# A change to a kernel

A Trainium2 kernel in raw Bass. Each change is traced through the code before it is run; then its result is given, and at the end why.

## The inputs

The reference program's inputs, by name, type and shape:

~~~text
x: float32 [3125, 64]
src: int32 [100000]
dst: int32 [100000]
edge_attr_64: float32 [100000, 64]
L0_gnn_Wq: float32 [64, 256]
L0_gnn_Wk: float32 [64, 256]
L0_gnn_Wv: float32 [64, 256]
L0_gnn_Wo: float32 [256, 64]
L0_gnn_gamma: float32 [64]
L0_gnn_beta: float32 [64]
L1_gnn_W0: float32 [3, 64, 64]
L1_gnn_b0: float32 [64]
L1_gnn_W1: float32 [3, 64, 64]
L1_gnn_b1: float32 [64]
L2_gnn_W1: float32 [64, 128]
L2_gnn_b1: float32 [128]
L2_gnn_ln_g: float32 [128]
L2_gnn_ln_b: float32 [128]
L2_gnn_W2: float32 [128, 64]
L2_gnn_b2: float32 [64]
L2_gnn_eps: float32 [1]
L3_gnn_fc_w: float32 [64, 64]
L3_gnn_attn_w: float32 [1, 128]
~~~

## The kernel

This version passes the check below. Parts that the changes do not touch are left out, as marked.

~~~python
from contextlib import ExitStack
import numpy as np
import concourse.bass as bass
import concourse.mybir as mybir
F32 = mybir.dt.float32
BF16 = mybir.dt.bfloat16
I32 = mybir.dt.int32
I16 = mybir.dt.int16
ALU = mybir.AluOpType
ACT = mybir.ActivationFunctionType
AX = mybir.AxisListType
P = 128
N = 3125
D = 64
E = 100000
H = 4
NB = -(-N // P)
# ... lines 18 to 20 left out
T = 8
# ... lines 22 to 38 left out
assert P * IC > G * MAXWIN + Q and G * GE == E and KEYS <= 1024 and IC % IQ == 0 and 3 * IC <= 512
assert max(OFF) + SUB <= W and OFF[-1] <= PAD and LASTB >= N + PAD and W <= NPW - LASTB
# ... lines 41 to 57 left out
assert C2 * CE == E and TC * TP == CE and P * IC2 >= C2 * MAXWIN2 + 4 and OVB * ROW % ZL == 0
# ... lines 59 to 61 left out
class Last:
    def __init__(self, R):
        at = NB * SP3 * D // 2 + 60
        assert at >= 2460
# ... lines 66 to 80 left out
        assert at <= NPW
# ... lines 82 to 84 left out
    def did(self, ins):
        ins.then_inc(self.sem, 1)
        self.n += 1
        return self.n
    def settle(self, step=None):
        self.eng.wait_ge(self.sem, self.base + (step or self.n))
    def step(self, ins):
        self.did(ins)
        self.settle()
def over(ap, shape):
    return ap.unsqueeze(2).to_broadcast(shape)
# ... lines 96 to 111 left out
def bring_edges(S, sp, i, s):
    g = sp.value_load(S.items[bass.ds(i, 1), 0:1], min_val=0, max_val=G - 1)
    sp.dma_start(S.spot[:, s, :], S.items[bass.ds(i, 1), :].to_broadcast([P, 2])).then_inc(S.brought[s], 16)
# ... lines 115 to 126 left out
def front(nc, I, S, sb, sem):
# ... lines 128 to 151 left out
    assert at[0] <= end_of_fields
# ... lines 153 to 164 left out
    rampI, ramp = take(NB, I32), take(NB)[0:TP, :]
# ... lines 166 to 189 left out
    assert at[0] <= NB * NP, at[0]
# ... lines 191 to 202 left out
    S.clears = 1 + NB
    upto = lambda b: LATE + b * (C2 - LATE) // NB
    with nc.Block() as block:
        @block.sync
        def _(sp):
# ... lines 208 to 222 left out
            sp.dma_start(S.zrow.unsqueeze(0), zrow[0:1, 0:ROW]).then_inc(q["stored"], 16)
# ... lines 224 to 233 left out
        def _(g):
# ... lines 235 to 243 left out
            g.iota(rampI, pattern=[[1, NB]], base=0, channel_multiplier=0).then_inc(q["consta"], 1)
# ... lines 245 to 276 left out
        def _(v):
# ... lines 278 to 290 left out
            own.did(v.tensor_copy(S.identb[:, :], S.ident[:, :]))
            v.wait_ge(q["consta"], 2)
            own.did(v.tensor_copy(ramp, rampI[0:TP, :]))
            own.step(v.tensor_tensor(stri, tri, S.ident[:, :], ALU.subtract))
            own.step(v.tensor_copy(strib, stri))
            def hot(c):
                v.tensor_tensor(oh[:, c % 2, :, :], over(hi[:, c * TC:(c + 1) * TC], [TP, TC, NB]),
                                ramp.unsqueeze(1).to_broadcast([TP, TC, NB]), ALU.is_equal).then_inc(q["oh"], 1)
# ... lines 299 to 327 left out
            v.tensor_tensor(edges[0:TP, :, 1, :], edges[0:TP, :, 0, :], offI[0:TP, :].unsqueeze(1).to_broadcast([TP, G, T]),
# ... lines 329 to 335 left out
            own.step(v.tensor_tensor(spans[0:G, :, :], lims[0:G, :, :], offs[0:G, :].unsqueeze(1).to_broadcast([G, 2, T]), ALU.subtract))
# ... lines 337 to 361 left out
            def reaches():
# ... lines 363 to 370 left out
                v.tensor_copy(nwB[0:C2, :], gm[0:C2, 4:5].to_broadcast([C2, P])).then_inc(q["nw"], 1)
            def firsts():
# ... lines 373 to 376 left out
                v.tensor_copy(dB[0:C2, :], gm[0:C2, 6:7].to_broadcast([C2, P])).then_inc(q["nw"], 1)
            def items2():
# ... lines 379 to 388 left out
                own.step(v.tensor_tensor(past, over(ifl, full), ends[:, 0:C2].unsqueeze(1).to_broadcast(full), ALU.is_ge))
                own.did(v.tensor_reduce(gi, past, AX.X, ALU.add))
                own.step(v.tensor_tensor(moved, past, jumps[:, 0:C2].unsqueeze(1).to_broadcast(full), ALU.mult))
# ... lines 392 to 448 left out
        def _(act):
            def clear(c0, c1):
                act.dma_start(S.sorted[c0 * SLOTS:c1 * SLOTS, :].rearrange("(c p r) w -> p c (r w)", p=P, r=SLOTS // P),
                              zrow.unsqueeze(1).to_broadcast([P, c1 - c0, ZL])).then_inc(S.cleared, 16)
# ... lines 453 to 503 left out
        def _(pe):
            def count(c):
# ... lines 506 to 508 left out
                for t in range(TC - 1):
                    mm = pe.matmul(S.bank[s][0:TP, (t + 1) * NB:TC * NB], onesb[0:TP, 0:TP],
                                   oh[:, s, t, :].unsqueeze(1).to_broadcast([TP, TC - 1 - t, NB]),
# ... lines 512 to 595 left out
def attend(nc, I, S, sb, sem):
# ... lines 597 to 599 left out
    lo = sb("lo", [P, 2, T, P], BF16)
# ... lines 601 to 613 left out
    q = {n: sem("a_" + n) for n in (
        "rwin0", "rwin1", "zero", "spot_free",
        "lo", "squares", "lo_free", "hot", "hot_free", "turned", "moved", "scores", "scores_free", "soft", "expo", "ao", "ao_free", "carrier",
# ... lines 617 to 622 left out
    assert OFF[0] == 0 and all(OFF[t + 1] <= OFF[t] + SUB for t in range(T - 1)) and W // 2 < SEEN < W and OFF[FIRST[1]] <= W // 2
    assert T * H * SUB == 512 and 2 * D == P and Q % 2 == 0
# ... lines 625 to 628 left out
    with nc.Block() as block:
        @block.sync
        def _(sp):
            n = quads_of(sp)
            def begin(i, s):
                sp.wait_ge(q["spot_free"], i + 1)
                sp.wait_ge(q["lo"], i + 1)
# ... lines 636 to 647 left out
            sp.dma_start(S.sorted[bass.ds(r + OVB, P), :], S.zrow[0:ROW].unsqueeze(0).to_broadcast([P, ROW])).then_inc(S.tail, 16)
# ... lines 649 to 675 left out
        def _(v):
# ... lines 677 to 692 left out
            with v.Fori(0, quads_of(v)) as j:
                for s in range(Q):
# ... lines 695 to 711 left out
                    own.step(v.tensor_tensor(at[0:TP, :, :], S.ramp[0:TP, 0:SUB].unsqueeze(1).to_broadcast([TP, T, SUB]),
                                             over(near[0:TP, 1, :], [TP, T, SUB]), ALU.is_equal))
                    v.wait_ge(q["scores"], i + 2)
                    for r in range(2):
                        v.tensor_tensor(prod[0:TP, r:T:2, :, :], scores_at(odd, r).rearrange("p (u h w) -> p u h w", u=HT, h=H),
                                        at[0:TP, r:T:2, :].unsqueeze(2).to_broadcast([TP, HT, H, SUB]), ALU.mult).then_inc(q["scores_free"], 1)
# ... lines 718 to 735 left out
                    v.tensor_tensor(AO[0:TP, :, :, :], at[0:TP, :, :].unsqueeze(2).to_broadcast(four),
                                    a4.unsqueeze(3).to_broadcast(four), ALU.mult).then_inc(q["ao"], 1)
# ... lines 738 to 746 left out
                    assert own.n == STEPS + 2 * odd, (own.n, s)
# ... lines 748 to 752 left out
        def _(act):
            act.sem_inc(q["u_free"], 1)
            act.sem_inc(q["moved"], 2)
            act.sem_inc(q["lo"], Q)
# ... lines 757 to 762 left out
            nc.scalar.activation(S.Apad[:, third1:third2].bitcast(F32), blank[:, 0:1].to_broadcast([P, (third2 - third1) // 2]), ACT.Copy
# ... lines 764 to 769 left out
            def rows(n, s, seen):
                act.wait_ge(landed[s], seen)
                act.wait_ge(q["lo_free"], n + 1)
                for t in range(T):
                    op = nc.scalar.activation(lo[0:TP, s % 2, t, :], S.ramp[0:TP, 0:P], ACT.Square, bias=edges[0:TP, s, 3, t:t + 1])
                op.then_inc(q["squares"], 1)
                act.wait_ge(q["squares"], n + 1)
                nc.scalar.activation(lo[0:TP, s % 2, :, :], lo[0:TP, s % 2, :, :], ACT.Relu, bias=ones[0:TP, :], scale=-1.0).then_inc(q["lo"], 1)
# ... lines 778 to 795 left out
        def _(pe):
# ... lines 797 to 831 left out
            with pe.Fori(0, n) as j:
                for s in range(Q):
# ... lines 834 to 838 left out
                    pe.wait_ge(q["scores_free"], 2 * i + 2)
                    pe.wait_ge(q["moved"], i + 3)
                    for t in range(T):
                        rows = slice(t % 2 * D, t % 2 * D + D)
                        mm = pe.matmul(scores_at(odd, t % 2)[:, t // 2 * H * SUB:(t // 2 + 1) * H * SUB], hT[rows, t // 2, :],
                                       rwin[rows, odd, :, OFF[t]:OFF[t] + SUB], start=True, stop=True, skip_group_check=True)
                    mm.then_inc(q["scores"], 1)
                    if s < Q - 1:
                        turn(i + 1, s + 1, j)
                    weigh(i, (s - 1) % Q)
                    pe.wait_ge(q["lo"], i + Q + 1)
                    pe.wait_ge(q["count_free"], 2 * i + 2)
                    for t in range(T):
                        pe.wait_ge(q["hot"], T * i + t + 1)
                        k0, k1 = OFF[t] * NB, OFF[t] * NB + SK
                        for k in range(2):
                            c0, c1 = max(k0, k * HK), min(k1, (k + 1) * HK)
                            if c0 < c1:
                                at0 = 2048 + 512 * k - k * HK
                                mm = pe.matmul(S.ps[:, at0 + c0:at0 + c1], lo[0:TP, odd, t, :], hot[0:TP, t, c0 - k0:c1 - k0],
                                               start=(t == FIRST[k]), stop=False, skip_group_check=True)
                        mm.then_inc(q["hot_free"], 1)
                    pe.wait_ge(q["hot_free"], T * i + 2 * T)
                    pe.sem_inc(q["lo_free"], 1)
                    pe.sem_inc(q["counted"], 1)
                    if odd:
                        project(pair, 2)
            weigh(n * Q, Q - 1)
            project(n * (Q // 2), 1)
def split3(nc, own, src, parts):
    v = nc.vector
    own.step(v.tensor_copy(parts[:, :, 0, :], src))
    own.step(v.tensor_tensor(src, src, parts[:, :, 0, :], ALU.subtract))
    own.step(v.tensor_copy(parts[:, :, 1, :], src))
    own.step(v.tensor_tensor(parts[:, :, 2, :], src, parts[:, :, 1, :], ALU.subtract))
TAKE = 2
AHEAD = 2
def take_back(S, sp, r, rows):
    counts = S.A.rearrange("p (b k n) -> p b k n", b=NB, k=2)
    sp.dma_start(counts[:, r:r + rows], S.counts[r:r + rows].rearrange("b k p n -> p b k n")).then_inc(S.back[r // TAKE], 16)
def spread(nc, I, S, sb, sem):
    f3 = [P, NB, D]
    flat = "p b f -> p (b f)"
    work = sb("w_work", [P, 6784], F32)
    view = lambda a, b: work[:, a:b]
    T0, T1, X = (view(k * NB * D, (k + 1) * NB * D).rearrange("p (b f) -> p b f", f=D) for k in range(3))
    T2 = X
    XT = view(5600, 5600 + 2 * P)[0:D, :].rearrange("p (s c) -> p s c", s=2)
    turnedY = view(5856, 5856 + 5 * D).rearrange("p (m f) -> p m f", m=5)
    fresh = view(6176, 6176 + 5 * D).rearrange("p (m f) -> p m f", m=5)
    offdiag = view(6176, 6176 + P // 2).bitcast(BF16)
    pieces = (S.R[:, 0:NB * SP3 * D // 2].bitcast(BF16), view(3200, 3200 + NB * SP3 * D // 2).bitcast(BF16))
    parts = S.R[:, 0:NB * SP3 * D // 2].bitcast(BF16).rearrange("p (b s f) -> p b s f", b=NB, s=SP3)
    dinv = sb("t_dinv", [P, 3, NB], F32)
    eps = sb("t_eps", [P, 1], F32)
    diag = view(5600, 5600 + P)
    L = S.L
    st = sb("t_st", [P, 4, NB], F32)[:, :, :]
    deg = sb("t_deg", [P, 4, NB], F32)
    gam = sb("t_gam", [P, 2, D], F32)
    ones = sb("t_ones", [P, 1], BF16)
    red = sb("c_red", [P, 2, D], F32)
    Wc = sb("c_w", [D, 2, 3, D], F32)
    bias = sb("c_b", [P, 2, D], F32)
    zeros = sb("c_zeros", [P, SP3 * D], BF16)
    UN = 5
    assert NB % UN == 0
    load, to = S.load, S.to
    GROUPS = ((0, 7), (7, 13), (13, 19), (19, NB))
    GN = len(GROUPS)
    GB = max(z - a for a, z in GROUPS)
    WIDE = GB * P
    size = lambda n: GROUPS[n % GN][1] - GROUPS[n % GN][0]
    cols_of = lambda n: slice(*GROUPS[n % GN])
    es = view(0, 2 * NB * ROW).rearrange("p (s b c) -> p s b c", s=2, b=NB)
    msg = view(4000, 4000 + 2 * GB * D).rearrange("p (s b f) -> p s b f", s=2, b=GB)
    lo = view(4896, 4896 + WIDE).bitcast(BF16).rearrange("p (s b w) -> p s b w", s=2, b=GB)
    ohg = view(5792, 5792 + SP3 * D // 2).bitcast(BF16)
    oslo = view(5888, 5888 + NB).bitcast(BF16)[:, 0:NB]
    ramp1 = view(5920, 5920 + P)
    ramp1b = view(6048, 6048 + P // 2).bitcast(BF16)
    hi128 = view(6112, 6112 + NB)
    ge0, ok = (view(6140 + 2 * NB * k, 6140 + 2 * NB * (k + 1)).rearrange("p (s b) -> p s b", s=2) for k in range(2))
    slo = view(6240, 6240 + NB).bitcast(BF16).rearrange("p (s b) -> p s b", s=2)
    oes = view(6700, 6700 + ROW)
    omsg = view(6444, 6444 + D)
    spot = view(6510, 6514).bitcast(I32).rearrange("p (s c) -> p s c", s=2)
    oidx = view(6514, 6518).bitcast(I32)
    ohT = S.R[:, 0:WIDE].bitcast(BF16).rearrange("p (s w) -> p s w", s=2)
    hw = S.R[:, 896:896 + SP3 * D].bitcast(BF16).rearrange("p (s k f) -> p s k f", s=2, k=SP3)
    dl = S.R[:, 1088:1088 + NB].bitcast(BF16).rearrange("p (s b) -> p s b", s=2)
    rampI = view(6522, 6522 + P).bitcast(I32)
    hiI = view(6650, 6650 + NB).bitcast(I32)
    left = S.R[:, 1116:1116 + 2 * GB * D].rearrange("p (s b f) -> p s b f", s=2, b=GB)
    low = S.R[:, 1116 + 2 * GB * D:1116 + 3 * GB * D].bitcast(BF16).rearrange("p (s b f) -> p s b f", s=2, b=GB)
    upper = lambda t: t.bitcast(BF16).rearrange("p s b (f u) -> p s b f u", u=2)[:, :, :, :, 1]
    mp = (upper(msg), upper(left), low)
# ... lines 936 to 941 stand in the diff
    qc = {n: sem("c_" + n) for n in ("w", "ready", "var", "root", "x", "xdone", "hdone", "h", "tail", "stored", "zeros")}
    props = [{n: sem(f"c_{n}{k}") for n in ("prod", "free", "own", "sum") if (n, k) != ("sum", 1)} for k in range(4)]
    cl = {n: sem("k_" + n) for n in ("tp", "xt", "y", "t", "y1", "yfree", "hi", "r", "mid", "lo", "out", "wd")}
    qr = {n: sem("r_" + n) for n in ("ready", "carrier", "pace")}
    qm = {n: sem("m_" + n) for n in (
        "es0", "es1", "hw0", "hw1", "spot0", "spot1", "const", "consti", "own", "own2", "dl", "bc", "oht", "hg", "x", "hi", "rem", "low", "lo",
        "sc", "seeded", "oes", "oidx", "ohg", "ob", "ob_free", "omsg", "o_free")}
    spans = [S.bank[k][:, 0:WIDE // 2].bitcast(BF16) for k in range(2)]
    assert 5 * 2 * NB + 25 <= 6444 and 1116 + GB * SP3 * D <= 2460 and 4896 + WIDE <= 5792
    groups = [(i, j, min(4, i - j)) for i in range(1, NB) for j in range(0, i, 4)]
    KEPT = (0, 2, 5, 10, 15, 20, NB)
    kept = [sem(f"t_kept{k}") for k in range(len(KEPT) - 1)]
    STAGE = (1, 4, 7)
    counts = S.A.rearrange("p (b k n) -> p b k n", b=NB, k=2)
    AFTER = 16
    LEAD = 3
    PACED = (0, 1, 3, 4, 6)
    FEW = 2
    RUNS = HALF // RUN
    ACC = 2048
    acc = S.ps[:, ACC:ACC + NB * D].rearrange("p (b f) -> p b f", f=D)
    def block_at(r, c):
        return S.A[:, r * NP + c * P:r * NP + (c + 1) * P]
    def pairs_of(eng):
        return eng.value_load(S.ovn[0:1, 6:7], min_val=1, max_val=-(-(C2 * MAXWIN2 + 1) // 2))
    def rest_of(eng):
        return eng.value_load(S.ovn[0:1, 1:2], min_val=1, max_val=-(-E // P))
    with nc.Block() as block:
        @block.sync
        def _(sp):
            sp.dma_start(T0, S.h0.rearrange("(b p) f -> p b f", p=P)).then_inc(q["h"], 16)
            def both(c):
                for hf in range(2):
                    for r in range(RUNS):
                        sp.wait_ge(S.sc[hf][r], c * (16 * RUN) + 16 * RUN)
                    sp.sem_inc(qr["ready"], 1)
                    bring_half(nc, I, S, sp, c + 1, hf)
            sp.sem_inc(qr["ready"], 2)
            for c in range(1, FEW):
                both(c)
            sp.wait_ge(q["pads"], 1)
            sp.dma_start(X[:, 0:NB - 1, :], I["x"][0:(NB - 1) * P, :].rearrange("(b p) f -> p b f", p=P)).then_inc(q["x"], 16)
            sp.dma_start(X[0:LAST, NB - 1, :], I["x"][(NB - 1) * P:N, :]).then_inc(q["x"], 16)
            sp.dma_start(gam[:, 0, :], I["L0_gnn_gamma"].unsqueeze(0).to_broadcast([P, D])).then_inc(q["gam"], 16)
            sp.dma_start(gam[:, 1, :], I["L0_gnn_beta"].unsqueeze(0).to_broadcast([P, D])).then_inc(q["gam"], 16)
            for k, (w, b) in enumerate(((I["L1_gnn_W0"], I["L1_gnn_b0"]), (I["L1_gnn_W1"], I["L1_gnn_b1"]))):
                sp.dma_start(Wc[:, k, :, :], w.rearrange("k i o -> i k o")).then_inc(qc["w"], 16)
                sp.dma_start(bias[:, k, :], b.unsqueeze(0).to_broadcast([P, D])).then_inc(qc["w"], 16)
            sp.dma_start(eps[:, :], I["L2_gnn_eps"].unsqueeze(0).to_broadcast([P, 1])).then_inc(q["gam"], 16)
            with sp.Fori(FEW, AFTER) as c:
                both(c)
            sp.wait_ge(q["turned"], 1)
            sp.dma_start(L.W1[0:D, :], I["L2_gnn_W1"]).then_inc(qc["tail"], 16)
            sp.dma_start(L.W1[D:D + 1, :], I["L2_gnn_b1"].unsqueeze(0)).then_inc(qc["tail"], 16)
            sp.dma_start(L.W2, I["L2_gnn_W2"]).then_inc(qc["tail"], 16)
            sp.dma_start(L.b2, I["L2_gnn_b2"].unsqueeze(0).to_broadcast([P, D])).then_inc(qc["tail"], 16)
            sp.dma_start(L.fc, I["L3_gnn_fc_w"]).then_inc(qc["tail"], 16)
            with nc.allow_non_contiguous_dma(reason="three columns of up to 128 values, once"):
                sp.dma_start(L.att, I["L3_gnn_attn_w"].rearrange("o (k c) -> c (o k)", k=2)).then_inc(qc["tail"], 16)
                sp.dma_start(L.g, I["L2_gnn_ln_g"].unsqueeze(1)).then_inc(qc["tail"], 16)
                sp.dma_start(L.b, I["L2_gnn_ln_b"].unsqueeze(1)).then_inc(qc["tail"], 16)
            with sp.Fori(AFTER, C2 - 1) as c:
                both(c)
            for hf in range(2):
                for r in range(RUNS):
                    sp.wait_ge(S.sc[hf][r], C2 * 16 * RUN)
                sp.sem_inc(qr["ready"], 1)
            rest = rest_of(sp)
            with sp.Fori(0, rest) as k:
                sp.wait_ge(qm["o_free"], k + 1)
                sp.dma_start(oes, S.sorted[bass.ds(k * P + OVB, P), :]).then_inc(qm["oes"], 16)
            sp.wait_ge(qm["ohg"], rest * 16)
            sp.wait_ge(props[3]["prod"], NB)
            for r in range(AHEAD):
                take_back(S, sp, r * TAKE, TAKE)
        @block.gpsimd
        def _(g):
            nc.clear_and_free_semaphores(S.done)
            g.iota(rampI, pattern=[[1, P]], base=1, channel_multiplier=0).then_inc(qm["consti"], 1)
# ... lines 1021 to 1046 left out
        def _(pe):
# ... lines 1048 to 1057 left out
            for n, (i, j, c) in enumerate(groups):
# ... lines 1059 to 1066 left out
                for m in range(c):
                    mm = pe.matmul(S.bank[n % 3 * 2][:, m * P:(m + 1) * P], block_at(i, j + m), S.identb[:, :], start=True, stop=True)
                if n % 7 == 6:
                    mm.then_inc(qr["pace"], 1)
                for m in range(c):
                    mm = pe.matmul(S.bank[n % 3 * 2 + 1][:, m * P:(m + 1) * P], block_at(j + m, i), S.identb[:, :], start=True, stop=True)
# ... lines 1073 to 1075 left out
            for n in range(7):
                for b in range(4 * n, min(4 * n + 4, NB)):
                    if b % 4 == 0 and n >= 6:
                        pe.wait_ge(q["one"], n - 5)
                    mm = pe.matmul(S.bank[n % 6][:, (b % 4) * P:(b % 4 + 1) * P], S.A[:, b * (NP + P):b * (NP + P) + P],
                                   S.identb[:, :], start=True, stop=True)
# ... lines 1082 to 1086 left out
                    pe.wait_ge(q["rowc"], 1)
                for j in range(NB):
                    mm = pe.matmul(S.bank[n % 6][0:1, 0:w], ones[:, :], S.A[:, j * NP + 512 * n:j * NP + 512 * n + w],
                                   start=(j == 0), stop=(j == NB - 1))
                    if j == NB // 2:
                        mm.then_inc(qr["pace"], 1)
                mm.then_inc(q["row"], 1)
            pe.wait_ge(q["rowc"], 7)
            for b in range(NB):
                mm = pe.transpose(S.bank[7][:, b:b + 1], S.hpT[0:1, b * P:(b + 1) * P], S.ident[0:1, 0:1])
                if b in (8, 16):
                    mm.then_inc(qr["pace"], 4)
            mm.then_inc(q["turned"], 1)
            pe.wait_ge(qc["ready"], 1)
            pe.wait_ge(cl["wd"], 1)
            for b in range(NB + 1):
                if b < NB:
                    if b >= 2:
                        pe.wait_ge(cl["xt"], b - 1)
                    pe.transpose(S.bank[4 + b % 2][0:D, 0:P], T0[:, b, :], S.ident[:, :]).then_inc(cl["tp"], 1)
                if b >= 1:
                    c = b - 1
                    pe.wait_ge(cl["xt"], c + 1)
                    if c >= 2:
                        pe.wait_ge(cl["yfree"], c - 1)
                    pe.matmul(S.bank[6 + c % 2][:, 0:3 * D], XT[:, c % 2, :], Wc[:, 0, :, :].rearrange("p k o -> p (k o)"),
                              start=True, stop=True).then_inc(cl["y"], 1)
            def turn_block(b, m):
                pe.wait_ge(cl["out"], b + 1)
                pe.wait_ge(cl["xt"], b + NB)
                pe.sem_inc(qr["carrier"], 1)
                pe.transpose(S.bank[5][0:D, 0:P], fresh[:, m, :], S.ident[:, :]).then_inc(cl["tp"], 1)
            def weigh_block(b, m):
                pe.wait_ge(cl["xt"], b + NB + 1)
                pe.wait_ge(cl["yfree"], b + NB)
                pe.matmul(S.bank[6 + m % 2][:, 0:3 * D], XT[:, m % 2, :], Wc[:, 1, :, :].rearrange("p k o -> p (k o)"),
                          start=True, stop=True).then_inc(cl["y"], 1)
            def block_of(k, i, m, linear):
                p = props[k]
                part = pieces[k % 2]
                pe.wait_ge(p["free"], i * UN + m + 1)
                for j in range(NB):
                    if m == 0 and (j == 0 or j > 20):
                        pe.wait_ge(cl["lo"], NB * k + (21 if j == 0 else j + 1))
                    if linear and j == 8:
                        turn_block(i * UN + (m - 1), (m - 1) % UN)
                    if linear and j == 17:
                        weigh_block(i * UN + (m - 1), (m - 1) % UN)
                    mm = pe.matmul(S.bank[m][:, 0:SP3 * D], block_at(j, i * UN + m),
                                   part[:, j * SP3 * D:(j + 1) * SP3 * D], start=(j == 0), stop=(j == NB - 1))
                    if j == NB // 2 and (i * UN + m) % 2 == 1:
                        mm.then_inc(qr["pace"], 1)
                mm.then_inc(p["prod"], 1)
            for k in range(4):
                if k == 1:
                    for m in range(UN):
                        block_of(k, 0, m, m >= 1)
                    for i in range(1, NB // UN):
                        for m in range(UN):
                            block_of(k, i, m, True)
                    turn_block(NB - 1, UN - 1)
                    weigh_block(NB - 1, UN - 1)
                else:
                    for i in range(NB // UN):
                        for m in range(UN):
                            block_of(k, i, m, False)
            pe.sem_inc(qm["sc"], 2)
            pe.wait_ge(qc["h"], 2)
            for n in range(4):
                w = min(512, NB * D - 512 * n)
                mm = pe.matmul(S.bank[4 + n][:, 0:w], diag, T0.rearrange(flat)[:, 512 * n:512 * n + w], start=True, stop=False,
                               skip_group_check=True)
                if n < 3:
                    mm.then_inc(qr["pace"], 1)
            mm.then_inc(qm["seeded"], 1)
            pe.wait_ge(qm["dl"], 1)
            for n in range(2):
                for b in range(size(n)):
# ... lines 1165 to 1170 stand in the diff
                for d in range(SP3):
                    mm = pe.matmul(S.bank[2][:, b * D:(b + 1) * D], ohT[:, 0, b * P:(b + 1) * P], hw[:, 0, d, :],
                                   start=(d == 0), stop=(d == SP3 - 1))
            mm.then_inc(qm["hg"], 1)
            with pe.Fori(0, pairs_of(pe)) as jj:
                for s in range(2):
                    i = jj * 2 + s
                    def broadcast(n):
                        k, s1 = n % 2, (s + n // GN) % 2
                        if n == GN:
                            pe.wait_ge(qm["dl"], i + 2)
                        for b in range(size(n)):
                            c = GROUPS[n % GN][0] + b
                            mm = pe.transpose(spans[k][:, b * P:(b + 1) * P], dl[:, s1, c:c + 1].to_broadcast([P, P]),
                                              S.identb[:, :])
                            if b == 0 and s * GN + n - 2 in PACED:
                                mm.then_inc(qr["pace"], 1)
                        mm.then_inc(qm["bc"], 1)
                    def gather(n):
                        k, s1 = n % 2, (s + n // GN) % 2
                        if n == GN:
                            pe.wait_ge(qm[f"hw{s1}"], jj * 16 + 16 + 16 * s)
                        pe.wait_ge(qm["oht"], i * GN + n + 1)
                        for b in range(size(n)):
                            for d in range(SP3):
                                mm = pe.matmul(S.bank[2 + k][:, b * D:(b + 1) * D],
                                               ohT[:, k, b * P:(b + 1) * P], hw[:, s1, d, :], start=(d == 0), stop=(d == SP3 - 1))
                        mm.then_inc(qm["hg"], 1)
                    def scatter(n):
                        k = n % 2
                        pe.wait_ge(qm["lo"], i * GN + n + 1)
                        pe.wait_ge(qm["low"], i * GN + n + 1)
                        for b in range(size(n)):
                            for d in range(SP3):
                                mm = pe.matmul(acc[:, GROUPS[n][0] + b, :], lo[:, k, b, :], mp[d][:, k, b, :], start=False, stop=False,
                                               skip_group_check=True)
                        mm.then_inc(qm["sc"], 1)
                    for n in range(GN):
                        gather(n + 1)
                        broadcast(n + 2)
                        scatter(n)
            with pe.Fori(0, rest_of(pe)) as k:
                pe.wait_ge(qm["omsg"], k + 1)
                for n in range(GN):
                    pe.wait_ge(qm["ob"], k * GN + n + 1)
                    for b in range(size(n)):
                        for d in range(SP3):
                            mm = pe.matmul(acc[:, GROUPS[n][0] + b, :], lo[:, n % 2, b, :], omp[:, d, :], start=False, stop=False,
                                           skip_group_check=True)
                    mm.then_inc(qm["ob_free"], 1)
        @block.scalar
        def _(act):
            def keep(k):
                r0, r1 = KEPT[k], KEPT[k + 1]
                act.dma_start(S.counts[r0:r1].rearrange("b k p n -> p b k n"), counts[:, r0:r1]).then_inc(kept[k], 16)
            for k in range(3):
                keep(k)
            for n, (i, j, c) in enumerate(groups):
                if j == 0 and i in STAGE:
                    keep(STAGE.index(i) + 3)
                act.wait_ge(q["pair"], n + 1)
                act.copy(S.A[:, i * NP + j * P:i * NP + (j + c) * P], S.bank[n % 3 * 2 + 1][:, 0:c * P]).then_inc(q["back_a"], 1)
            act.wait_ge(q["var"], 1)
            root(nc, st, NB).then_inc(q["root"], 1)
            act.wait_ge(q["store"], 1)
            act.dma_start(S.xs.rearrange("(p b) f -> p b f", p=P), X).then_inc(q["stored"], 16)
            act.wait_ge(q["var2"], 1)
            root(nc, st, NB).then_inc(q["root2"], 1)
            for n in range(7):
                w = min(512, NP - 512 * n)
                act.wait_ge(q["row"], n + 1)
                act.copy(S.hpT[0:1, 512 * n:512 * n + w], S.bank[n % 6][0:1, 0:w]).then_inc(q["rowc"], 1)
            act.wait_ge(q["rdeg"], 1)
            nc.scalar.activation(deg[:, 2, :], deg[:, 1, :], ACT.Sqrt).then_inc(q["rootd"], 1)
            def piece(k, b, d):
                return pieces[k % 2][:, bass.ds(b * (SP3 * D) + d * D, D)]
            def turned_block(b, n, slot, bank):
# ... lines 1248 to 1259 left out
            for b in range(NB):
# ... lines 1261 to 1263 left out
                if b >= UN:
                    act.wait_ge(cl["lo"], b - UN + 1)
# ... lines 1266 to 1271 left out
            for k in range(1, 4):
                with act.Fori(0, NB // UN) as i:
                    for m in range(UN):
                        b = i * UN + m
                        if k == 2:
                            act.wait_ge(cl["y"], b + NB)
                            turned_block(b, b + NB, m % 2, S.bank[5])
                            act.wait_ge(cl["lo"], b + (2 * NB - UN + 1))
# ... lines 1280 to 1286 left out
            act.wait_ge(cl["lo"], 4 * NB)
            act.dma_start(T1, S.xs.rearrange("(p b) f -> p b f", p=P)).then_inc(qc["x"], 16)
            act.wait_ge(qc["zeros"], 1)
            act.dma_start(S.h3[NP:NP3].rearrange("(k n) s f -> n k (s f)", n=P), zeros[:, :].unsqueeze(1).to_broadcast([P, 4, SP3 * D])
# ... lines 1291 to 1302 left out
            def bring(i, s, g, b):
                act.dma_start(spot[:, s, :], S.items2[bass.ds(i, 1), :].to_broadcast([P, 2])).then_inc(qm[f"spot{s}"], 16)
# ... lines 1305 to 1330 left out
        def _(v):
# ... lines 1332 to 1334 left out
            own.step(v.tensor_scalar(offdiag, S.identb[:, :], -1.0, 1.0, ALU.mult, ALU.add))
# ... lines 1336 to 1364 left out
            row = lambda k: gam[:, k, :].unsqueeze(1).to_broadcast(f3)
# ... lines 1366 to 1379 left out
            v.wait_ge(q["rootd"], 1)
            own.step(v.tensor_tensor(dinv[:, 0, :], deg[:, 2, :], deg[:, 0, :], ALU.mult))
            own.did(v.scalar_tensor_tensor(dinv[:, 1, :], dinv[:, 0, :], -2.0, dinv[:, 0, :], ALU.mult, ALU.mult))
            own.step(v.tensor_scalar(dinv[:, 2, :], dinv[:, 0, :], -1.0, None, ALU.mult))
            v.sem_inc(cl["wd"], 1)
            v.memset(zeros[:, :], 0.0).then_inc(qc["zeros"], 1)
            f0, f1 = T0.rearrange(flat), T1.rearrange(flat)
            def block(t, b):
                return t[:, bass.ds(b * D, D)]
            def weighed(c, b, n, bank):
                v.wait_ge(cl["t"], n + 1)
                v.tensor_scalar(block(f1, b), bank[:, D:2 * D], dinv[:, 0, bass.ds(b, 1)], None, ALU.mult).then_inc(cl["y1"], 1)
                v.tensor_tensor(block(f0, b), bank[:, 0:D], bias[:, c, :], ALU.add).then_inc(cl["yfree"], 1)
                v.wait_ge(cl["y1"], n + 1)
            def remainder(k, b, src):
                v.wait_ge(cl["hi"], b + NB * k + 1)
                v.tensor_tensor(src, src, pieces[k % 2][:, bass.ds(b * (SP3 * D), D)], ALU.subtract).then_inc(cl["r"], 1)
            def lowest(k, b, src):
                v.wait_ge(cl["mid"], b + NB * k + 1)
                v.tensor_tensor(pieces[k % 2][:, bass.ds(b * (SP3 * D) + 2 * D, D)], src,
                                pieces[k % 2][:, bass.ds(b * (SP3 * D) + D, D)], ALU.subtract).then_inc(cl["lo"], 1)
            def summed(k, i, m, factor, target):
                p = props[k]
                mine = Own(v, p["own"], i * (UN * 2) + m * 2)
                b = i * UN + m
                v.wait_ge(p["prod"], b + 1)
                mine.step(v.tensor_reduce(red[:, m % 2, :], S.bank[m][:, 0:SP3 * D].rearrange("p (s f) -> p f s", s=SP3), AX.X, ALU.add))
                v.sem_inc(p["free"], 1)
                mine.step(v.scalar_tensor_tensor(block(target, b) if k != 1 else fresh[:, m, :], red[:, m % 2, :], dinv[:, factor, bass.ds(b, 1)], block(target, b),
                                                 ALU.mult, ALU.add))
                v.sem_inc(p["sum"] if k != 1 else cl["out"], 1)
            for b in range(NB):
                weighed(0, b, b, S.bank[6 + b % 2])
                remainder(0, b, turnedY[:, b % UN, :])
                if b >= 1:
                    lowest(0, b - 1, turnedY[:, (b - 1) % UN, :])
                if b == NB // 2:
                    v.sem_inc(props[0]["free"], UN)
            lowest(0, NB - 1, turnedY[:, (NB - 1) % UN, :])
            v.wait_ge(q["stored"], 16)
            def linear(i, m):
                b, slot = i * UN + (m - 1), (m - 1) % UN
                weighed(1, b, b + NB, S.bank[6 + slot % 2])
                remainder(2, b, turnedY[:, slot, :])
                lowest(2, b, turnedY[:, slot, :])
            for k in range(4):
                if k == 1:
                    for m in range(UN):
                        summed(1, 0, m, 2, f0)
                        if m >= 1:
                            linear(0, m)
                    with v.Fori(1, NB // UN) as i:
                        for m in range(UN):
                            summed(1, i, m, 2, f0)
                            linear(i, m)
                    v.sem_inc(props[2]["free"], UN)
                    linear(NB // UN, 0)
                else:
                    with v.Fori(0, NB // UN) as i:
                        for m in range(UN):
                            summed(k, i, m, 1 if k != 3 else 2, f1 if k != 3 else f0)
                            if k != 3:
                                remainder(k + 1, i * UN + m, block(f1, i * UN + m))
                                lowest(k + 1, i * UN + m, block(f1, i * UN + m))
                    if k != 3:
                        v.sem_inc(props[k + 1]["free"], UN)
            v.scalar_tensor_tensor(diag, S.ident[:, :], eps[:, :], S.ident[:, :], ALU.mult, ALU.add).then_inc(qc["h"], 1)
            v.wait_ge(qc["x"], 16)
            v.wait_ge(props[3]["sum"], NB)
            own.step(v.scalar_tensor_tensor(T1, T0, 0.0, T1, ALU.max, ALU.add))
            v.sem_inc(qc["xdone"], 1)
            norm_steps(nc, own, T1, T0, T2, st, D, True, turn_of(qc, "var", "root"))
            v.sem_inc(qc["h"], 1)
            own.step(v.tensor_copy(T2, T0))
            split3(nc, own, T2, parts)
            v.sem_inc(qc["hdone"], 1)
            v.wait_ge(qc["stored"], 48)
            own = Own(v, qm["own2"])
            v.wait_ge(qm["consti"], 3)
            own.did(v.tensor_copy(ramp1, rampI))
# ... lines 1460 to 1465 stand in the diff
            def begin(i, s, seen):
                mine = Own(v, qm["own"], i * STEPS)
                v.wait_ge(qm[f"spot{s}"], seen)
                v.wait_ge(qm[f"es{s}"], seen)
                mine.step(v.tensor_scalar(dl[:, s, :], es[:, s, :, D + 1], spot[:, s, 1:2], 1.0, ALU.subtract, ALU.subtract))
                v.sem_inc(qm["dl"], 1)
                mine.did(v.tensor_tensor(ge0[:, s, :], es[:, s, :, D], hi128, ALU.subtract))
                mine.step(v.scalar_tensor_tensor(ok[:, s, :], dl[:, s, :], float(W2 - 1), dl[:, s, :], ALU.subtract, ALU.mult))
                mine.step(v.scalar_tensor_tensor(slo[:, s, :], ok[:, s, :], 0.0, ge0[:, s, :], ALU.is_le, ALU.mult))
                assert mine.n == STEPS
            def there(k, n, at):
                v.wait_ge(qm["bc"], at + n + 1)
                w = size(n) * P
                v.tensor_scalar(ohT[:, k, 0:w], spans[k][:, 0:w], pidx[:, 0:1], None, ALU.is_equal).then_inc(qm["oht"], 1)
            begin(0, 0, 16)
            there(0, 0, 0)
            with v.Fori(0, pairs_of(v)) as jj:
                for s in range(2):
                    i = jj * 2 + s
                    for n in range(GN):
                        k, m, cols = n % 2, size(n), cols_of(n)
                        v.wait_ge(qm["hg"], i * GN + n + 1)
                        v.wait_ge(qm["sc"], i * GN + n + 1)
                        v.tensor_tensor(msg[:, k, 0:m, :], S.bank[2 + k][:, 0:m * D].rearrange("p (b f) -> p b f", f=D),
                                        es[:, s, cols, 0:D], ALU.add).then_inc(qm["x"], 1)
# ... lines 1491 to 1497 stand in the diff
                        if n == 1:
                            begin(i + 1, 1 - s, jj * 16 + 16 + 16 * s)
            v.wait_ge(qc["tail"], 128)
            own.step(v.tensor_reduce(L.mean, L.W1, AX.X, ALU.add))
            own.step(v.tensor_scalar(L.mean, L.mean, 1.0 / (2 * D), None, ALU.mult))
            own.step(v.tensor_scalar(L.W1, L.W1, L.mean, None, ALU.subtract))
            begun = own.n
            v.wait_ge(qm["sc"], pairs_of(v) * (2 * GN) + 2)
            v.sem_inc(qm["ob_free"], 2)
            REST = 8
            with v.Fori(0, rest_of(v)) as k:
                mine = Own(v, qm["own2"], k * REST + begun)
                v.wait_ge(qm["oes"], k * 16 + 16)
                mine.step(v.tensor_scalar(oslo, hi128, oes[:, D:D + 1], -1.0, ALU.subtract, ALU.mult))
                def rows(n):
                    v.wait_ge(qm["ob_free"], k * GN + n + 1)
                    m = size(n)
                    v.tensor_tensor(lo[:, n % 2, 0:m, :], ramp1b.unsqueeze(1).to_broadcast([P, m, P]),
                                    over(oslo[:, cols_of(n)], [P, m, P]), ALU.is_equal).then_inc(qm["ob"], 1)
                rows(0)
                rows(1)
                v.wait_ge(qm["ohg"], k * 16 + 16)
                mine.step(v.tensor_reduce(omsg, ohg.rearrange("p (d f) -> p f d", d=SP3), AX.X, ALU.add))
                mine.step(v.tensor_tensor(omsg, omsg, oes[:, 0:D], ALU.add))
                mine.step(v.tensor_scalar(omsg, omsg, 0.0, None, ALU.max))
                mine.step(v.tensor_copy(omp[:, 0, :], omsg))
                mine.step(v.tensor_tensor(omsg, omsg, omp[:, 0, :], ALU.subtract))
                mine.step(v.tensor_copy(omp[:, 1, :], omsg))
                mine.step(v.tensor_tensor(omp[:, 2, :], omsg, omp[:, 1, :], ALU.subtract))
                v.sem_inc(qm["omsg"], 1)
                for n in range(2, GN):
                    rows(n)
                v.wait_ge(qm["ob_free"], k * GN + GN + 2)
                v.sem_inc(qm["o_free"], 1)
                assert mine.n == REST
def mlp(nc, I, S, sem):
    L, X, Z = S.L, S.X, S.Z
    GB = 4
    STEPS = -(-NB // GB)
    W = GB * P
    acc = S.ps[:, 2048:2048 + NB * D].rearrange("p (b f) -> p b f", f=D)
    U = Z[:, :, 0:D]
    XT = S.R[0:D + 1, 0:W]
    HT = S.R[0:D, W:2 * W]
    pre = S.R[:, 2 * W:3 * W].rearrange("p (b f) -> p b f", f=P)
    hidT = S.R[:, 3 * W:4 * W]
    junk = S.R[:, 4 * W:4 * W + P]
    st = S.R[:, 4 * W + P:4 * W + P + 7 * NB].rearrange("p (k b) -> p k b", b=NB)
    SQ, STD, INV, MEAN, SQ3, STD3, INV3 = range(7)
    run, seen = S.rows[:, 0, :], S.rows[:, 1, :].bitcast(BF16).rearrange("p (s n) -> p s n", s=2)
    turned, hidden, back, second, third, last = S.bank[0], (S.bank[1], S.bank[2]), S.bank[3], S.bank[4], S.bank[5], S.bank[6]
    q = {n: sem("l_" + n) for n in (
        "x", "own", "const", "u", "tp", "xt", "hid", "square", "root", "inv", "pre", "ztp", "zt", "sec", "free2", "centred",
        "square3", "root3", "inv3", "htp", "ht", "z", "zdone", "seen", "max", "fct", "wz")}
    def blocks(g):
        return range(g * GB, min((g + 1) * GB, NB))
    def size(g):
        return len(blocks(g))
    def cols(g):
        return slice(g * GB, g * GB + size(g))
    def of(bank, g, w):
        return bank[:, 0:size(g) * w].rearrange("p (b f) -> p b f", f=w)
    with nc.Block() as block:
        @block.sync
        def _(sp):
            for r in range(AHEAD * TAKE, NB, TAKE):
                take_back(S, sp, r, min(TAKE, NB - r))
        @block.gpsimd
        def _(g):
            nc.clear_and_free_semaphores(S.over)
        @block.tensor
        def _(pe):
            def turn(g):
                if g >= 1:
                    pe.wait_ge(q["xt"], g)
                else:
                    pe.wait_ge(q["u"], 2)
                for n, b in enumerate(blocks(g)):
                    mm = pe.transpose(turned[0:D, n * P:(n + 1) * P], U[:, b, :], S.ident[:, :])
                mm.then_inc(q["tp"], 1)
            def first(g):
                pe.wait_ge(q["xt"], g + 1)
                if g >= 2:
                    pe.wait_ge(q["pre"], g - 1)
                    pe.wait_ge(q["square"], sum(size(k) for k in range(g - 1)))
                for n, b in enumerate(blocks(g)):
                    mm = pe.matmul(hidden[g % 2][:, n * P:(n + 1) * P], XT[:, n * P:(n + 1) * P], L.W1, start=True, stop=True)
                mm.then_inc(q["hid"], 1)
            def turn_hidden(g):
                pe.wait_ge(q["pre"], g + 1)
                if g >= 1:
                    pe.wait_ge(q["zt"], g)
                for n, b in enumerate(blocks(g)):
                    mm = pe.transpose(back[:, n * P:(n + 1) * P], pre[:, n, :], S.ident[:, :])
                mm.then_inc(q["ztp"], 1)
            def second_of(g):
                pe.wait_ge(q["zt"], g + 1)
                if g >= 1:
# ... lines 1596 to 1697 left out
        def _(v):
# ... lines 1699 to 1732 left out
            own.step(v.tensor_tensor(X[:, :, :], X[:, :, :], L.b2.unsqueeze(1).to_broadcast([P, NB, D]), ALU.add))
# ... lines 1734 to 1743 left out
def gat(nc, I, S, sb, sem, out):
# ... lines 1745 to 1762 left out
    with nc.Block() as block:
# ... lines 1764 to 1777 left out
        def _(pe):
# ... lines 1779 to 1783 left out
            for n in range(GR):
                for c in range(4 * n, min(4 * n + 4, NB)):
                    mm = pe.transpose(S.bank[n][:, (c % 4) * P:(c % 4 + 1) * P], c1[:, c:c + 1].to_broadcast([P, P]), S.ident[:, :])
                mm.then_inc(q["row1"], 1)
            for n in range(GR):
                if n >= 1:
                    pe.wait_ge(q["got1"], n)
                for c in range(4 * n, min(4 * n + 4, NB)):
                    mm = pe.transpose(S.bank[(n + 7) % 8][:, (c % 4) * P:(c % 4 + 1) * P], c2[:, c:c + 1].to_broadcast([P, P]), S.ident[:, :])
# ... lines 1793 to 1873 left out
def build(nc, I, out):
    with ExitStack() as ctx:
# ... lines 1876 to 1884 left out
        S = Shared()
        S.Apad = keep("A", [P, PAD + NB * NP], BF16)
        S.A = S.Apad[:, PAD:PAD + NB * NP]
        S.ident = keep("ident", [P, P], F32)
        S.identb = keep("identb", [P, P], BF16)
        S.count = keep("count", [1, 3], I32)
        S.ovn = keep("ovn", [1, 8], I32)
        S.cleared, S.tail, S.padded = (nc.alloc_semaphore(n) for n in ("cleared", "tail", "padded"))
        S.back = [nc.alloc_semaphore(f"back{k}") for k in range(-(-NB // TAKE))]
        S.landed = [nc.alloc_semaphore(f"landed{hf}") for hf in range(2)]
        S.sc = [[nc.alloc_semaphore(f"sc{hf}{r}") for r in range(2)] for hf in range(2)]
        S.brought, S.got = ([nc.alloc_semaphore(f"{n}{s}") for s in range(Q)] for n in ("brought", "got"))
        S.ps = ctx.enter_context(nc.psum_tensor("ps", [P, 4096], F32))
        S.bank = [S.ps[:, 512 * k:512 * (k + 1)] for k in range(8)]
        S.items = dram("items", [P * IC, 2], I32)
        S.h0, S.xs, S.hs, S.x2 = (dram(n, [NP, D]) for n in ("h0", "x1", "h1", "x2"))
        S.edges = dram("edge_table", [TP, G, 5, T])
        S.rt = dram("rt", [2 * D, H, NPW])
        S.h3 = dram("h3", [NP3, SP3, D], BF16)
        S.items2 = dram("items2", [P * IC2, 2], I32)
        S.pairs = dram("edge_pairs", [E, 2])
        S.pos = dram("places", [P, C2 * TC], I32)
        S.sorted = dram("sorted_edges", [SORTED + SPARE, ROW])
        S.zrow = dram("zero_row", [ROW])
        S.counts = dram("counts", [NB, 2, P, NP // 2], BF16)
# ... lines 1910 to 1961 left out
~~~

## The check

Each version is built for the chip and then run in the instruction-level simulator with its race detector on. The run must end, and the outputs must be finite and agree with the reference within bounds. A version can fail by a data race, a semaphore race, a deadlock, NaN or inf, wrong values, a read of memory that it has not written, or a refusal by the build. The simulator fills memory that was never written with NaN and refuses most reads of bytes that still belong to an earlier tile.

## Change 1, to the kernel above

~~~diff
--- before.py
+++ after.py
@@ -936,6 +936,8 @@
     omp = view(6340, 6340 + SP3 * D // 2).bitcast(BF16).rearrange("p (d f) -> p d f", d=SP3)
     pidx = S.R[:, 1114:1116]
     pidxI = view(6675, 6676).bitcast(I32)
+    place1 = pidx[:, 1:2].bitcast(BF16)[:, 0:1]
+    rampP = [S.bank[2 + k][:, WIDE // 2:WIDE // 2 + P // 2].bitcast(BF16) for k in range(2)]
     q = {n: sem("t_" + n) for n in (
         "x", "h", "gam", "own", "pair", "back_v", "back_a", "hpt", "hpt_free", "one", "var", "root", "turned",
         "rdeg", "rootd", "store", "stored", "var2", "root2", "pads", "all", "row", "rowc")}
@@ -1165,6 +1167,8 @@
                     c = GROUPS[n][0] + b
                     mm = pe.transpose(spans[n][:, b * P:(b + 1) * P], dl[:, 0, c:c + 1].to_broadcast([P, P]), S.identb[:, :])
                 mm.then_inc(qm["bc"], 1)
+            for k in range(2):
+                pe.transpose(rampP[k], place1.to_broadcast([P, P]), S.identb[:, :])
             pe.wait_ge(qm["hw0"], 16)
             pe.wait_ge(qm["oht"], 1)
             for b in range(size(0)):
@@ -1460,6 +1464,7 @@
             own.did(v.tensor_copy(ramp1b, rampI))
             own.did(v.tensor_copy(hi128, hiI))
             own.step(v.tensor_copy(pidx[:, 0:1], pidxI))
+            own.step(v.tensor_scalar(place1, pidx[:, 0:1], 1.0, None, ALU.add))
             v.sem_inc(qm["const"], 1)
             v.sem_inc(qm["o_free"], 1)
             STEPS = 4
@@ -1491,7 +1496,7 @@
                         there(1 - k, n + 1, i * GN)
                         v.wait_ge(qm["hi"], i * GN + n + 1)
                         v.tensor_tensor(left[:, k, 0:m, :], msg[:, k, 0:m, :], mp[0][:, k, 0:m, :], ALU.subtract).then_inc(qm["rem"], 1)
-                        v.tensor_tensor(lo[:, k, 0:m, :], ramp1b.unsqueeze(1).to_broadcast([P, m, P]),
+                        v.tensor_tensor(lo[:, k, 0:m, :], rampP[k].unsqueeze(1).to_broadcast([P, m, P]),
                                         over(slo[:, s, cols], [P, m, P]), ALU.is_equal).then_inc(qm["lo"], 1)
                         v.wait_ge(qm["rem"], i * GN + n + 1)
                         v.tensor_tensor(low[:, k, 0:m, :], left[:, k, 0:m, :], mp[1][:, k, 0:m, :], ALU.subtract).then_inc(qm["low"], 1)
~~~

### Trace

1. Hunks in order.
 - `place1` names the low bf16 half of S.R f32 column 1115. `rampP[k]` names f32 columns 448:512 of bank 2+k, viewed as 128 bf16 values.
 - PE gains two transposes after the two prologue broadcasts.
 - VectorE gains one `own.step` that writes `place1 = pidx + 1`.
 - The `lo` one-hot in the pairs loop reads `rampP[k]` instead of `ramp1b`.

2. Space in the bank. GROUPS sizes are 7, 6, 6, 6, so GB = 7 and WIDE = 896. `gather` writes at most 7*64 = 448 f32 columns of bank 2+k. `rampP[k]` starts at 448 and ends at 512, the end of the bank, so no byte is shared with a gather output.

3. Space in S.R. `hw` ends at 896+192 = 1088, `dl` covers 1088:1113, `pidx` 1114:1116, and `left` starts at 1116. Column 1115 lies inside `pidx`, and every printed use takes only `pidx[:, 0:1]`. The earlier `parts` owner of these columns (0:2400) is released by `v.wait_ge(qc["stored"], 48)`, which precedes the new write. An omitted use of column 1115 cannot be excluded.

4. Value. `dl` counts from 0, since `ok` accepts 0 to W2-1, and `ohT` compares it with `pidx`. So `pidx` should be the partition number p, though its iota is left out. `place1[p]` is p+1, between 1 and 128, exact in bf16. Transposing its broadcast puts p+1 in column p of every partition. `ramp1b` came from iota `base=1`, the same 1 to 128. The equality test sees identical numbers.

5. Does PE read `place1` too early? VectorE runs `own.step(... place1 ...)`, which waits for its own increment, and only then `begin(0, 0, 16)` raises `dl`. PE passes `pe.wait_ge(qm["dl"], 1)` before the new transposes. The preceding `own.step` on `pidx[:, 0:1]` also settles before `place1` reads it. The extra count in `own2` flows into `begun = own.n`, so the rest loop's base moves with it.

6. Legality. The input is a bf16 [P,1] column broadcast to [P,P], and the output is bf16 in PSUM, the same form as the `spans` transposes. Output is unit step, 128 elements, 4-byte start: every pair is an aligned word. The new `tensor_tensor` has one PSUM input (`rampP`) and one SBUF input (`slo`); the Trainium skill's PSUM page allows at most one PSUM tensor input for VectorE. Its output `lo` is SBUF.

7. Are banks 2 and 3 idle when the transposes write? Propagation used `S.bank[m]` for m 0 to 4, read by `summed`. PE has passed `pe.wait_ge(qc["h"], 2)`, raised after `props[3]["sum"]` reached NB. Those reads are over.

8. Do later gathers destroy the ramp? Each `start=(d == 0)` clears the written bits of the whole bank. The Trainium skill's PSUM page says only bits are cleared and unwritten bytes keep their data. VectorE only reads the ramp and no matmul accumulates there, so the cleared bits do not matter. Existing gathers rely on that too: block 0's result survives the start of block 1.

9. Is the ramp complete before the first read? It precedes gather(0) on PE; MATMULs complete in program order, and VectorE's n=0 trip waits `hg` >= 1 from gather(0)'s last matmul. For n=1, `hg` >= 2 covers `rampP[1]`.

10. Bank conflict: can PE write bank 2+k while VectorE reads `rampP[k]`? On trip n, gather(n) into that bank is finished, by the `hg` wait of i*GN+n+1. Gather(n+1) writes the other bank. Gather(n+2) is the next write to bank 2+k. PE's order is gather(n+1), broadcast(n+2), scatter(n), then gather(n+2). `scatter(n)` waits `lo` >= i*GN+n+1, and that count is raised by the very instruction that reads `rampP[k]`. So gather(n+2) follows the read.
 - First trip: i=0, n=0: gather(1) uses bank 3; gather(2) into bank 2 follows `lo` >= 1.
 - Middle: i=1, n=1: the read is of bank 3; gather(3) is behind `lo` >= 6.
 - Item boundary: n=3 reads bank 3; gather(4) is bank 2, and the next trip's gather(1) on bank 3 follows scatter(3)'s wait. GN = 4 is even, so parity holds across s and the loop edge.
 - Last trip: one extra gather goes to bank 2 while bank 3 is read; nothing later in the rest loop writes banks 2 or 3.

11. Other engines. Broadcasts use banks 0 and 1, `acc` banks 4 to 7. ScalarE's lines in this phase are partly left out; its visible duties concern SBUF message pieces. The rest loop still uses `ramp1b`, whose writer remains. The only wait added is the one in the new `own.step`, which VectorE's own increment meets, so no new cycle arises.

12. The riskiest new access is the longer VectorE hold on bank 2+k, past the `msg` read. It is closed by `pe.wait_ge(qm["lo"], i * GN + n + 1)` standing before the next gather on that bank. No fault is found, so a pass is forecast.

Verdict before the run: it passes the check (chance of passing: 88 in 100).

### Result

The version passed the check. It also gave the right result on a Trainium2 chip.

## Why change 1 passed

A near version failed with a data race:

~~~text
PsumBankConflict: PSUM bank conflict (core 0): DVE WRITE(ps) and the earlier PE WRITE(ps) both use PSUM bank 7, partitions 0-31, and nothing orders them: the earlier instruction is PE instruction #7753 and engine DVE is only synchronized with PE instructions through #7749.
Prior Instruction I-8274 :  PE Matmult out=[dt.float32@ps_set+3584:[[4096, 128], [1, 64]]] in=[dt.float32@w_work_set+1536:[[6784, 128], [1, 64]], dt.float32@w_work_set+5600:[[6784, 128], [1, 128]]] start_tensor_calc=True stop_tensor_calc=False tile_size=(128, 128) tile_position=(0, 0)  update:S[m_seeded]++1
[cut]
~~~

From that version to this one (the hunks that bear on the fault; one other is left out):

~~~diff
--- before.py
+++ after.py
@@ -917,6 +917,5 @@
     oslo = view(5888, 5888 + NB).bitcast(BF16)[:, 0:NB]
     ramp1 = view(5920, 5920 + P)
-    ramp1p = S.bank[7][:, 512 - P:512]
-    assert NB * D <= 2048 - P
+    ramp1b = view(6048, 6048 + P // 2).bitcast(BF16)
     hi128 = view(6112, 6112 + NB)
     ge0, ok = (view(6140 + 2 * NB * k, 6140 + 2 * NB * (k + 1)).rearrange("p (s b) -> p s b", s=2) for k in range(2))
@@ -938,4 +937,6 @@
     pidx = S.R[:, 1114:1116]
     pidxI = view(6675, 6676).bitcast(I32)
+    place1 = pidx[:, 1:2].bitcast(BF16)[:, 0:1]
+    rampP = [S.bank[2 + k][:, WIDE // 2:WIDE // 2 + P // 2].bitcast(BF16) for k in range(2)]
     q = {n: sem("t_" + n) for n in (
         "x", "h", "gam", "own", "pair", "back_v", "back_a", "hpt", "hpt_free", "one", "var", "root", "turned",
@@ -1167,4 +1168,6 @@
                     mm = pe.transpose(spans[n][:, b * P:(b + 1) * P], dl[:, 0, c:c + 1].to_broadcast([P, P]), S.identb[:, :])
                 mm.then_inc(qm["bc"], 1)
+            for k in range(2):
+                pe.transpose(rampP[k], place1.to_broadcast([P, P]), S.identb[:, :])
             pe.wait_ge(qm["hw0"], 16)
             pe.wait_ge(qm["oht"], 1)
@@ -1459,7 +1462,8 @@
             v.wait_ge(qm["consti"], 3)
             own.did(v.tensor_copy(ramp1, rampI))
-            own.did(v.tensor_copy(ramp1p, rampI))
+            own.did(v.tensor_copy(ramp1b, rampI))
             own.did(v.tensor_copy(hi128, hiI))
             own.step(v.tensor_copy(pidx[:, 0:1], pidxI))
+            own.step(v.tensor_scalar(place1, pidx[:, 0:1], 1.0, None, ALU.add))
             v.sem_inc(qm["const"], 1)
             v.sem_inc(qm["o_free"], 1)
@@ -1493,5 +1497,5 @@
                         v.wait_ge(qm["hi"], i * GN + n + 1)
                         v.tensor_tensor(left[:, k, 0:m, :], msg[:, k, 0:m, :], mp[0][:, k, 0:m, :], ALU.subtract).then_inc(qm["rem"], 1)
-                        v.tensor_tensor(lo[:, k, 0:m, :], ramp1p.unsqueeze(1).to_broadcast([P, m, P]),
+                        v.tensor_tensor(lo[:, k, 0:m, :], rampP[k].unsqueeze(1).to_broadcast([P, m, P]),
                                         over(slo[:, s, cols], [P, m, P]), ALU.is_equal).then_inc(qm["lo"], 1)
                         v.wait_ge(qm["rem"], i * GN + n + 1)
~~~

The easiest break was the bank that now holds the ramp. VectorE reads `rampP[k]` from bank 2+k late in each trip, after the `msg` read, while PE writes the same banks in `gather`. `pe.wait_ge(qm["lo"], i * GN + n + 1)` in `scatter(n)` keeps it right: the increment comes from the reading instruction itself, and PE issues the next gather into that bank only afterwards. The first write is ordered as well: PE passes `pe.wait_ge(qm["dl"], 1)`, which follows the settled write of `place1`.

The near version put the ramp in `ramp1p = S.bank[7][:, 512 - P:512]` and let VectorE write it with `own.did(v.tensor_copy(ramp1p, rampI))`. Bank 7 is also the last bank of `acc`; PE seeds it in the `n` loop ending in `mm.then_inc(qm["seeded"], 1)`. The message names this pair: a DVE write, and a 64-column PE matmul that updates `m_seeded`, both in bank 7, with DVE synchronized only through #7749 against #7753. The columns are disjoint, but the bank is shared. The rule, in the message and the PSUM page, is by bank, not by address. Here PE makes the ramp itself, so VectorE no longer writes it into PSUM, and the ramp leaves the accumulator's bank.

The trace in hindsight. The forecast was right. Step 10 decided it, with steps 5 and 9 for the first write and read. Its counts hold on recount: at i=1, n=1 the wait is 1*4+1+1 = 6. Step 2's 7*64 = 448 and step 3's bounds also recount. One remark is off: step 11 says ScalarE's visible duties concern SBUF message pieces, but the ScalarE lines printed for this phase only start DMAs. Step 3's doubt about column 1115, step 4's reading of the `pidx` iota and step 11's ScalarE duties rested on left-out lines; the simulator pass and the right result on the chip settle them for this run.

To carry over. When a VectorE constant moves into PSUM, check by whole bank, not by columns, which engine writes it and which PE matmuls touch that bank, and find for each VectorE write or read the semaphore wait that separates it from them.
